# A change to a kernel

A Trainium2 kernel in raw Bass. Each change is traced through the code before it is run; then its result is given, and at the end why.

## The inputs

The reference program's inputs, by name, type and shape:

~~~text
dense_ctx: float32 [2048, 16]
ids: int32 [2048, 39]
tbl_0: float32 [1000, 32]
tbl_1: float32 [125000, 32]
tbl_2: float32 [12500, 32]
tbl_3: float32 [1250, 32]
tbl_4: float32 [1000, 32]
tbl_5: float32 [1250, 32]
tbl_6: float32 [125000, 32]
tbl_7: float32 [125000, 32]
tbl_8: float32 [1250, 32]
tbl_9: float32 [1250, 32]
tbl_10: float32 [1000, 32]
tbl_11: float32 [125000, 32]
tbl_12: float32 [1250, 32]
tbl_13: float32 [1000, 32]
tbl_14: float32 [125000, 32]
tbl_15: float32 [125000, 32]
tbl_16: float32 [1000, 32]
tbl_17: float32 [125000, 32]
tbl_18: float32 [1250, 32]
tbl_19: float32 [12500, 32]
tbl_20: float32 [1250, 32]
tbl_21: float32 [1250, 32]
tbl_22: float32 [1250, 32]
tbl_23: float32 [12500, 32]
tbl_24: float32 [12500, 32]
tbl_25: float32 [1250, 32]
tbl_26: float32 [1000, 32]
tbl_27: float32 [1250, 32]
tbl_28: float32 [1000, 32]
tbl_29: float32 [1000, 32]
tbl_30: float32 [12500, 32]
tbl_31: float32 [1250, 32]
tbl_32: float32 [12500, 32]
tbl_33: float32 [1250, 32]
tbl_34: float32 [1000, 32]
tbl_35: float32 [1000, 32]
tbl_36: float32 [1000, 32]
tbl_37: float32 [1250, 32]
tbl_38: float32 [1250, 32]
W_top1: float32 [208, 512]
b_top1: float32 [512]
W_top2: float32 [512, 256]
b_top2: float32 [256]
W_top3: float32 [256, 1]
L0_rec_W1: float32 [1521, 128]
L0_rec_W2: float32 [2496, 128]
~~~

## The kernel

This version passes the check below. Lines that stand in the diff are not repeated here, as marked.

~~~python
from contextlib import ExitStack
import concourse.bass as bass
from concourse import mybir
F32 = mybir.dt.float32
BF16 = mybir.dt.bfloat16
I32 = mybir.dt.int32
ALU = mybir.AluOpType
ACT = mybir.ActivationFunctionType
P = 128
F = 39
D = 32
Q = 4
HID = 64
FIN1 = 64
CONV2 = 128
B = 2048
TILES = B // P
PAIRS = TILES // 2
PLACES = 32
HALF = PLACES // 2
COLS = HALF * Q * D
THIRDS = 3
ROWS = THIRDS * F
PRODUCTS = [(0, 1), (1, 2), (1, 3), (0, 2), (2, 3), (0, 3)]
LAST_USE = {1: 3, 2: 5, 3: 6}
STEPS = len(PRODUCTS) + 1
LAST_AT = 64
LAST_SHIFT = LAST_AT % F
W1T = -(-F * F // P)
W1LAST = F * F - (W1T - 1) * P
FH = -(-F // 2)
GS = HID + F
GM = Q * F
GROUPS = [3, 3, 3, 3, 3, 1]
SPREAD = sum(GROUPS[:3])
ZRING = 3
AHEAD = 2
CRING = 4
DENSE = 16
T1 = 512
T2 = 256
ROTATION = [(0, 0, 0), (1, 4, 6), (3, 15, 14), (10, 20, 27)]
# ... lines 43 to 49 stand in the diff
        def sem(name):
            return ctx.enter_context(nc.semaphore(name))
        ids_tile = [sb(f"ids_tile{u}", [P, F], I32) for u in range(2)]
        emb = [sb(f"emb{u}", [P, F * D], F32) for u in range(2)]
# ... lines 54 to 60 stand in the diff
        arena = sb("arena", [P, 2 * FH * 2 * P], F32)
        gram2 = arena[:, 0:FH * 2 * P].rearrange("p (h b) -> p h b", h=FH)
        gram1 = arena[:, FH * 2 * P:2 * FH * 2 * P].rearrange("p (h b) -> p h b", h=FH)
        w_fin2 = sb("w_fin2", [P, FH, CONV2], F32)
# ... lines 65 to 71 stand in the diff
        wt3 = sb("wt3", [P, T2 // P], F32)
        bias1 = sb("bias1", [P, T1 // P], F32)
        bias2 = sb("bias2", [P, T2 // P], F32)
        y_col = sb("y_col", [P, TILES], F32)
        y_row = sb("y_row", [TILES, P], F32)
        n_fold = W1T * STEPS * P // 2
        n_w1p = W1T * 3 * HID // 2
        fold = arena[:, 0:n_fold].bitcast(BF16).rearrange("p (t c) -> p t c", t=W1T)
        w1_parts = arena[:, n_fold:n_fold + n_w1p].bitcast(BF16).rearrange("p (s t k) -> p s t k", s=3, t=W1T)
        o = n_fold + n_w1p
        w1_in = arena[:, o:o + W1T * HID].rearrange("p (t k) -> p t k", t=W1T)
        w1_rem = arena[:, o + W1T * HID:o + 2 * W1T * HID].rearrange("p (t k) -> p t k", t=W1T)
        act1 = [arena[:, u * 2048:(u + 1) * 2048].rearrange("p (m b) -> p m b", m=T1 // P) for u in range(2)]
        act2 = [arena[:, 4096 + u * 1024:4096 + (u + 1) * 1024].rearrange("p (m b) -> p m b", m=T2 // P)
                for u in range(2)]
# ... lines 87 to 95 stand in the diff
        moves_begun = sem("moves_begun")
        gathered = [sem(f"gathered{u}") for u in range(2)]
        consts_loaded = sem("consts_loaded")
        fold_loaded = sem("fold_loaded")
        w1_loaded = sem("w1_loaded")
        fin_loaded = sem("fin_loaded")
        mlp_loaded = sem("mlp_loaded")
        zeroed = sem("zeroed")
        w1_split = sem("w1_split")
        w_folded = sem("w_folded")
        w_ready = sem("w_ready")
        arena_zero = sem("arena_zero")
# ... lines 108 to 116 stand in the diff
        last_squared = sem("last_squared")
        hid_first = sem("hid_first")
        hid_steps = sem("hid_steps")
        hid_turned = sem("hid_turned")
        xdiag_ready = sem("xdiag_ready")
        gram_filled = sem("gram_filled")
        gram_out = sem("gram_out")
        fin_done = sem("fin_done")
        fin_half_out = sem("fin_half_out")
        fin_out = sem("fin_out")
        l1_done = sem("l1_done")
        l1_act = sem("l1_act")
        l1_act_v = sem("l1_act_v")
        l2_done = sem("l2_done")
        l2_act = sem("l2_act")
        y_done = sem("y_done")
        y_copied = sem("y_copied")
# ... lines 134 to 139 stand in the diff
            sp.dma_start(ids_tile[1][:, :], ids_t[1]).then_inc(ids_loaded[1], 16)
            sp.wait_ge(zeroed, 1)
            w1_hid = W1[0:(W1T - 1) * P, 0:HID].rearrange("(t p) k -> p t k", p=P)
            sp.dma_start(w1_in[:, 0:W1T - 1, :], w1_hid).then_inc(w1_loaded, 16)
            sp.dma_start(w1_in[0:W1LAST, W1T - 1, :], W1[(W1T - 1) * P:F * F, 0:HID]).then_inc(w1_loaded, 16)
            sp.dma_start(fold, fold_c).then_inc(fold_loaded, 16)
            sp.dma_start(identf[:, :], identf_c).then_inc(consts_loaded, 16)
            sp.dma_start(dense_in[:, :, :], dense.rearrange("(t p) c -> p t c", p=P)).then_inc(consts_loaded, 16)
            sp.wait_ge(zeroed, 3)
            sp.dma_start(w_fin2[:, 0:FH - 1, :],
                         W2[0:(FH - 1) * P, :].rearrange("(h p) n -> p h n", p=P)).then_inc(fin_loaded, 16)
            sp.dma_start(w_fin2[0:HID, FH - 1, :], W2[(FH - 1) * P:F * HID, :]).then_inc(fin_loaded, 16)
            w1_fin = W1[:, HID:HID + FIN1].rearrange("(i r) k -> r i k", r=F)
            for h in range(FH):
                sp.dma_start(w_fin1[0:F, h, :], w1_fin[:, 2 * h, :]).then_inc(fin_loaded, 16)
                if h < FH - 1:
                    sp.dma_start(w_fin1[64:64 + F, h, :], w1_fin[:, 2 * h + 1, :]).then_inc(fin_loaded, 16)
            with nc.allow_non_contiguous_dma(reason="a few hundred words"):
# ... lines 158 to 165 stand in the diff
                    back = STEPS * (chunk - 2) + LAST_USE[3] if u == 1 else STEPS * (chunk - 1) + LAST_USE[u - 1]
                    if not (isinstance(back, int) and back <= 0):
                        sp.wait_ge(multiplied, back)
                        sp.sem_inc(moves_begun, 1)
                    for g in range(THIRDS):
                        r = ROTATION[u][g]
                        sp.dma_start(x_moved[slot][g * F:(g + 1) * F, :],
                                     x_rows[k % 2][r:r + F, :]).then_inc(moved[slot], 16)
            def move_last(k, chunk):
                if not (isinstance(chunk, int) and chunk == 0):
                    sp.wait_ge(hid_steps, STEPS * chunk)
# ... lines 177 to 195 stand in the diff
            pair_body(PAIRS - 1, True)
            sp.wait_ge(multiplied, STEPS * 4 * PAIRS)
            sp.dma_start(wt1a[:, :], W_top1[FIN1:FIN1 + CONV2, :]).then_inc(mlp_loaded, 16)
            sp.dma_start(wt1b[0:FIN1, :], W_top1[0:FIN1, :]).then_inc(mlp_loaded, 16)
            sp.dma_start(wt1b[FIN1:FIN1 + DENSE, :],
                         W_top1[FIN1 + CONV2:FIN1 + CONV2 + DENSE, :]).then_inc(mlp_loaded, 16)
            sp.dma_start(wt2[:, :, :], W_top2.rearrange("(m p) n -> p m n", p=P)).then_inc(mlp_loaded, 16)
            sp.wait_ge(y_copied, 2)
            sp.dma_start(y_out.rearrange("(t p) c -> t (p c)", p=P), y_row[:, :]).then_inc(stored, 16)
            sp.wait_ge(stored, 16)
        @block.gpsimd
        def _(pool):
            def look_up(u):
                for f in range(F):
                    pool.indirect_dma_start(
                        out=emb[u][:, f * D:(f + 1) * D], out_offset=None, in_=tables[f],
                        in_offset=bass.IndirectOffsetOnAxis(ap=ids_tile[u][:, f:f + 1], axis=0),
                    ).then_inc(gathered[u], 16)
            for u in range(2):
                pool.wait_ge(ids_loaded[u], 16)
                look_up(u)
            with pool.Fori(0, PAIRS - 1) as p:
# ... lines 218 to 248 stand in the diff
                mm.then_inc(hid_steps, 1)
            def gram_group(k, j, chunk):
                if j == 0:
                    pe.wait_ge(hid_turned, 2 * chunk + 2)
# ... lines 253 to 295 stand in the diff
            pe.wait_ge(consts_loaded, 32)
            for t in range(TILES):
# ... lines 298 to 317 stand in the diff
                for m in range(T1 // P):
                    i = n * (T1 // P) + m
                    if i >= 4:
                        pe.wait_ge(l1_act if i % 2 == 0 else l1_act_v, (i - 4) // 2 + 1)
                    o1 = hidden[:, (i % 4) // 2, i % 2, :]
                    nc.tensor.matmul(o1, wt1a[:, m * P:(m + 1) * P], z_conv2[:, bs], start=True, stop=False)
                    nc.tensor.matmul(o1, wt1b[:, m * P:(m + 1) * P], z_rest[:, bs], start=False,
                                     stop=True).then_inc(l1_done, 1)
            def layer2(n):
                pe.wait_ge(l1_act, 2 * n + 2)
                pe.wait_ge(l1_act_v, 2 * n + 2)
                for m in range(T2 // P):
# ... lines 330 to 343 stand in the diff
            for n in range(NB):
                if n + 1 < NB:
                    layer1(n + 1)
                layer2(n)
                if n:
# ... lines 349 to 427 stand in the diff
                    act.wait_ge(l2_done, 2 * (n - 1))
                for m in range(0, T1 // P, 2):
                    i = n * (T1 // P) + m
                    act.wait_ge(l1_done, i + 1)
                    nc.scalar.activation(act1[n % 2][:, m, :], hidden[:, (i % 4) // 2, 0, :], ACT.Relu,
                                         bias=bias1[:, m:m + 1]).then_inc(l1_act, 1)
            NB = B // 512
            relu1(0)
            for n in range(NB):
                if n + 1 < NB:
                    relu1(n + 1)
                for m in range(T2 // P):
# ... lines 440 to 469 stand in the diff
                    return
                if t < 3:
# ... lines 472 to 478 stand in the diff
                def copy(u):
                    return x_moved[(3 * k + u - 1) % CRING][0:ROWS, :] if u else x_rows[k % 2][:, :]
                u, v = PRODUCTS[t]
                nc.vector.tensor_tensor(blocks[:, (6 * k + t) % ZRING, :], copy(u), copy(v),
                                        ALU.mult).then_inc(multiplied, 1)
            def turn_hidden(k, chunk):
                for kb in range(2):
                    if kb == 0:
                        dve.wait_ge(hid_first, chunk + 1)
                        if not (isinstance(chunk, int) and chunk < 4):
# ... lines 489 to 520 stand in the diff
            nc.vector.memset(xdiag[:, :, :], 0.0).then_inc(arena_zero, 1)
            dve.wait_ge(w1_loaded, 32)
            nc.vector.tensor_copy(w1_parts[:, 0], w1_in).then_inc(w1_split, 1)
            dve.wait_ge(w1_split, 1)
            nc.vector.tensor_tensor(w1_rem, w1_in, w1_parts[:, 0], ALU.subtract).then_inc(w1_split, 1)
            dve.wait_ge(w1_split, 2)
            nc.vector.tensor_copy(w1_parts[:, 1], w1_rem).then_inc(w1_split, 1)
            dve.wait_ge(w1_split, 3)
            nc.vector.tensor_tensor(w1_in, w1_rem, w1_parts[:, 1], ALU.subtract).then_inc(w1_split, 1)
# ... lines 530 to 550 stand in the diff
            with dve.Fori(1, PAIRS - 1) as p:
# ... lines 552 to 558 stand in the diff
                    dve.wait_ge(l2_done, 2 * (n - 1))
                for m in range(1, T1 // P, 2):
                    i = n * (T1 // P) + m
                    dve.wait_ge(l1_done, i + 1)
# ... lines 563 to 572 stand in the diff
    def pair(i, j, column):
        fold[i * F + j, column] = fold[j * F + i, column] = 1
    for t, (u, v) in enumerate(PRODUCTS):
        for g in range(THIRDS):
            for i in range(F):
                pair((i + ROTATION[u][g]) % F, (i + ROTATION[v][g]) % F, t * P + g * F + i)
    for i in range(F):
        pair(i, i, (STEPS - 1) * P + i)
        pair((LAST_SHIFT + i) % F, (LAST_SHIFT + i + LEFT) % F, (STEPS - 1) * P + LAST_AT + i)
    fold = np.ascontiguousarray(fold.reshape(W1T, P, STEPS * P).transpose(1, 0, 2))
    return fold, np.eye(P, dtype="float32")
def kernel(**inputs):
    import numpy as np
    import concourse.bacc as bacc
    from concourse.bass_utils import run_bass_kernel_spmd
    nc = bacc.Bacc("TRN2", target_bir_lowering=False, num_devices=1)
    fold, identf = constants()
    arrays = {n: np.ascontiguousarray(inputs[n]) for n in
              ["dense_ctx", "ids", *[f"tbl_{f}" for f in range(F)], "W_top1", "b_top1", "W_top2", "b_top2",
               "W_top3", "L0_rec_W1", "L0_rec_W2"]}
    arrays |= {"fold": fold, "identf": identf}
    arrays = {f"in_{n}": a for n, a in arrays.items()}
# ... lines 595 to 602 stand in the diff
~~~

## The check

Each version is built for the chip and then run in the instruction-level simulator with its race detector on. The run must end, and the outputs must be finite and agree with the reference within bounds. A version can fail by a data race, a semaphore race, a deadlock, NaN or inf, wrong values, a read of memory that it has not written, or a refusal by the build. The simulator fills memory that was never written with NaN and refuses most reads of bytes that still belong to an earlier tile.

## Change 1, to the kernel above

~~~diff
--- before.py
+++ after.py
@@ -43,7 +43,7 @@
 LEFT, = set(range(1, F // 2 + 1)) - {min((ROTATION[v][g] - ROTATION[u][g]) % F, (ROTATION[u][g] - ROTATION[v][g]) % F)
                                      for u, v in PRODUCTS for g in range(THIRDS)}
 def build(nc, dense, ids, tables, W_top1, b_top1, W_top2, b_top2, W_top3, W1, W2,
-          fold_c, identf_c, y_out):
+          fold_c, identf_c, turning, y_out):
     with ExitStack() as ctx:
         def sb(name, shape, dt):
             return ctx.enter_context(nc.sbuf_tensor(name, shape, dt))
@@ -54,7 +54,6 @@
         gst = [sb(f"gst{u}", [P, PLACES, GS], F32) for u in range(2)]
         x_rows = [sb(f"x_rows{u}", [ROWS, COLS], F32) for u in range(2)]
         x_moved = [sb(f"x_moved{u}", [P, COLS], F32) for u in range(CRING)]
-        x_thrice = sb("x_thrice", [P, HALF // 2, THIRDS, F], F32)
         blocks = sb("blocks", [ROWS, ZRING, COLS], F32)
         last = sb("last", [LAST_AT + F, COLS], F32)
         xdiag = sb("xdiag", [P, HALF, GM], F32)
@@ -65,7 +64,7 @@
         w_fin1 = sb("w_fin1", [P, FH, FIN1], F32)
         w_pairs = sb("w_pairs", [P, STEPS, HID], F32)
         identf = sb("identf", [P, P], F32)
-        fin_half = sb("fin_half", [FIN1, 2 * P], F32)
+        fin_half = sb("fin_half", [FIN1, P], F32)
         z_conv2 = sb("z_conv2", [P, B], F32)
         z_rest = sb("z_rest", [FIN1 + DENSE, B], F32)
         dense_in = sb("dense_in", [P, TILES, DENSE], F32)
@@ -87,9 +86,11 @@
         wt1a = x_moved[0][0:CONV2, 0:T1]
         wt1b = x_moved[0][0:FIN1 + DENSE, T1:2 * T1]
         wt2 = x_moved[0][:, 2 * T1:2 * T1 + T1 // P * T2].rearrange("p (m n) -> p m n", n=T2)
-        turned = ctx.enter_context(nc.psum_tensor("turned", [P, 1024], F32))
         hidden = ctx.enter_context(nc.psum_tensor("hidden", [P, 2, 2, 512], F32))
-        gram = ctx.enter_context(nc.psum_tensor("gram", [P, 512], F32))
+        gram = ctx.enter_context(nc.psum_tensor("gram", [P, 2, 512], F32))
+        fin = ctx.enter_context(nc.psum_tensor("fin", [P, 512], F32))
+        fin_conv2 = fin[:, 0:P]
+        fin_final1 = fin[:, P:2 * P]
         misc = ctx.enter_context(nc.psum_tensor("misc", [P, 512], F32))
         ids_loaded = [sem(f"ids_loaded{u}") for u in range(2)]
         tiles_begun = sem("tiles_begun")
@@ -108,9 +109,9 @@
         dense_turned = sem("dense_turned")
         dense_ready = sem("dense_ready")
         xt_ready = sem("xt_ready")
-        thrice_ready = sem("thrice_ready")
-        x_turned = sem("x_turned")
-        x_ready = sem("x_ready")
+        spilled = [sem(f"spilled{u}") for u in range(2)]
+        turned = [sem(f"turned{u}") for u in range(2)]
+        tripled = [sem(f"tripled{u}") for u in range(2)]
         moved = [sem(f"moved{u}") for u in range(CRING)]
         last_moved = sem("last_moved")
         multiplied = sem("multiplied")
@@ -134,6 +135,8 @@
         stored = sem("stored")
         ids_t = ids.rearrange("(t p) f -> t p f", p=P)
         block = ctx.enter_context(nc.Block())
+        def turns(k, p):
+            return 16 * (2 * p + k // 2 + 1)
         @block.sync
         def _(sp):
             sp.dma_start(ids_tile[0][:, :], ids_t[0]).then_inc(ids_loaded[0], 16)
@@ -158,8 +161,26 @@
                 sp.dma_start(wt3[:, :], W_top3.rearrange("(m p) n -> p (m n)", p=P)).then_inc(mlp_loaded, 16)
                 sp.dma_start(bias1[:, :], b_top1.rearrange("(m p) -> p m", p=P)).then_inc(mlp_loaded, 16)
                 sp.dma_start(bias2[:, :], b_top2.rearrange("(m p) -> p m", p=P)).then_inc(mlp_loaded, 16)
-            def move_copies(k, chunk):
-                sp.wait_ge(x_ready, 2 * chunk + 2)
+            def spill(u, times, wait=True):
+                sp.wait_ge(gathered[u], 16 * F * times)
+                sp.sem_inc(moves_begun, 1)
+                sp.dma_start(turning[u], emb[u][:, :]).then_inc(spilled[u], 16)
+            def turn_rows(k, chunk, p):
+                u = k // 2 % 2
+                sp.wait_ge(spilled[u], 16 * (p + 1 + k // 4))
+                if not (isinstance(chunk, int) and chunk < 2):
+                    sp.wait_ge(multiplied, STEPS * (chunk - 1))
+                    sp.wait_ge(last_squared, chunk - 1)
+                    sp.sem_inc(moves_begun, 1)
+                x_t = turning[u].rearrange("(s h) (f d) -> h f s d", h=2, d=D)
+                sp.dma_start(x_rows[k % 2][0:F, :].rearrange("f (s d) -> f s d", d=D),
+                             x_t[k % 2]).then_inc(turned[k % 2], 16)
+            def move_copies(k, chunk, p):
+                sp.wait_ge(turned[k % 2], turns(k, p))
+                for g in range(1, THIRDS):
+                    sp.dma_start(x_rows[k % 2][g * F:(g + 1) * F, :],
+                                 x_rows[k % 2][0:F, :]).then_inc(tripled[k % 2], 16)
+                sp.wait_ge(tripled[k % 2], 2 * turns(k, p))
                 sp.sem_inc(moves_begun, 1)
                 for u in range(1, 4):
                     slot = (3 * k + u - 1) % CRING
@@ -177,19 +198,30 @@
                     sp.sem_inc(moves_begun, 1)
                 r = (LAST_SHIFT + LEFT) % F
                 sp.dma_start(last[LAST_AT:LAST_AT + F, :], x_rows[k % 2][r:r + F, :]).then_inc(last_moved, 16)
+            def next_ids(u, p):
+                sp.dma_start(ids_tile[u][:, :],
+                             ids_t[bass.ds(2 * p + 2 + u, 1)].rearrange("o p f -> (o p) f")
+                             ).then_inc(ids_loaded[u], 16)
             def pair_body(p, last_pair):
-                if not last_pair:
-                    for u in range(2):
-                        sp.wait_ge(gathered[u], 16 * F * (p + 1))
-                        sp.sem_inc(moves_begun, 1)
-                        sp.dma_start(ids_tile[u][:, :],
-                                     ids_t[bass.ds(2 * p + 2 + u, 1)].rearrange("o p f -> (o p) f")
-                                     ).then_inc(ids_loaded[u], 16)
                 for k in range(4):
-                    move_last(k, 4 * p + k)
+                    chunk = 4 * p + k
+                    move_last(k, chunk)
+                    if k == 0:
+                        if not last_pair:
+                            next_ids(0, p)
+                        spill(1, p + 1)
+                        if not last_pair:
+                            next_ids(1, p)
+                    if k == 2 and not last_pair:
+                        spill(0, p + 2)
                     if not (last_pair and k == 3):
-                        move_copies(k + 1, 4 * p + k + 1)
-            move_copies(0, 0)
+                        move_copies(k + 1, chunk + 1, p)
+                    if not (last_pair and k >= 2):
+                        turn_rows(k + 2, chunk + 2, p)
+            spill(0, 1)
+            turn_rows(0, 0, 0)
+            move_copies(0, 0, 0)
+            turn_rows(1, 1, 0)
             pair_body(0, False)
             with sp.Fori(1, PAIRS - 1) as p:
                 pair_body(p, False)
@@ -218,31 +250,24 @@
                 for u in range(2):
                     pool.wait_ge(ids_loaded[u], 16 * (p + 2))
                     pool.wait_ge(xt_ready, 2 * p + u + 1)
+                    pool.wait_ge(spilled[u], 16 * (p + 1))
                     pool.sem_inc(tiles_begun, 1)
                     look_up(u)
         @block.tensor
         def _(pe):
-            def turn_x_rows(half, chunk):
-                pe.wait_ge(thrice_ready, 2 * chunk + half + 1)
-                if half or not (isinstance(chunk, int) and chunk == 0):
-                    pe.wait_ge(x_ready, 2 * chunk + half)
-                for r in range(HALF // 2):
-                    mm = nc.tensor.transpose(turned[0:ROWS, r * P:(r + 1) * P],
-                                             x_thrice[:, r, :, :].rearrange("p g f -> p (g f)"), identf[:, :])
-                mm.then_inc(x_turned, 1)
             def hidden_step(k, t, chunk):
                 pe.wait_ge(multiplied, STEPS * chunk + t + 1)
                 if t == STEPS - 1:
                     pe.wait_ge(last_squared, chunk + 1)
                 rows = ROWS if t < STEPS - 1 else LAST_AT + F
                 block = blocks[:, (6 * k + t) % ZRING, :] if t < STEPS - 1 else last[:, :]
-                block = block.rearrange("p (r q d) -> p r q d", q=Q, d=D)
+                block = block.rearrange("p (q c) -> p q c", q=Q)
                 for kb in range(2):
                     if t == 0 and not (isinstance(chunk, int) and chunk < 2):
                         pe.wait_ge(hid_turned, 2 * chunk - 3 + kb)
                     for q in range(Q):
                         mm = nc.tensor.matmul(hidden[32 * q:32 * q + 32, k % 2, kb, :],
-                                              w_pairs[0:rows, t, kb * 32:(kb + 1) * 32], block[:, :, q, :],
+                                              w_pairs[0:rows, t, kb * 32:(kb + 1) * 32], block[:, q, :],
                                               start=(t == 0), stop=(t == STEPS - 1))
                     if t == STEPS - 1 and kb == 0:
                         mm.then_inc(hid_first, 1)
@@ -253,43 +278,50 @@
                 if j in (0, 3):
                     pe.wait_ge(xdiag_ready, 2 * chunk + 1 + j // 3)
                 group = len(GROUPS) * chunk + j
-                if not (isinstance(group, int) and group == 0):
-                    pe.wait_ge(gram_out, group)
+                if not (isinstance(group, int) and group < 2):
+                    pe.wait_ge(gram_out, group - 1)
                 for r in range(GROUPS[j]):
                     place = sum(GROUPS[:j]) + r
-                    mm = nc.tensor.matmul(gram[0:GS, r * GM:(r + 1) * GM],
-                                          gst[k // 2][:, (k % 2) * HALF + place, 0:GS],
+                    mm = nc.tensor.matmul(gram[0:GS, j % 2, r * GM:(r + 1) * GM],
+                                          gst[k // 2][:, 2 * place + k % 2, 0:GS],
                                           xdiag[:, place, :], start=True, stop=True)
                 mm.then_inc(gram_filled, 1)
-            def final_sums(pair):
-                pe.wait_ge(gram_out, 4 * len(GROUPS) * (pair + 1))
-                for h in range(FH):
-                    mm = nc.tensor.matmul(misc[:, 0:2 * P], w_fin2[:, h, :], gram2[:, h, :],
-                                          start=(h == 0), stop=(h == FH - 1))
-                for h in range(FH):
-                    c = h % 2
-                    mm = nc.tensor.matmul(misc[64 * c:64 * c + 64, 2 * P:4 * P], w_fin1[0:64 + F, h, :],
-                                          gram1[0:64 + F, h, :], start=(h < 2), stop=(h >= FH - 2))
-                mm.then_inc(fin_done, 1)
-            def pair_body(p, first, last_pair):
+            def final_sums(t, parity, tile):
+                if t == 0:
+                    pe.wait_ge(gram_out, 2 * len(GROUPS) * (tile + 1))
+                    if not (isinstance(tile, int) and tile == 0):
+                        pe.wait_ge(fin_out, 2 * tile)
+                cols = slice(parity * P, (parity + 1) * P)
+                for n in range(2 * FH * t // STEPS, 2 * FH * (t + 1) // STEPS):
+                    h = n // 2
+                    if n % 2 == 0:
+                        mm = nc.tensor.matmul(fin_conv2, w_fin2[:, h, :], gram2[:, h, cols],
+                                              start=(h == 0), stop=(h == FH - 1))
+                    else:
+                        c = h % 2
+                        mm = nc.tensor.matmul(fin_final1[64 * c:64 * c + 64, :], w_fin1[0:64 + F, h, :],
+                                              gram1[0:64 + F, h, cols], start=(h < 2), stop=(h >= FH - 2))
+                if t == STEPS - 1:
+                    mm.then_inc(fin_done, 1)
+            def pair_body(p, first):
                 for k in range(4):
                     chunk = 4 * p + k
                     for t in range(STEPS):
                         hidden_step(k, t, chunk)
-                        if t < len(GROUPS) and (k or not first):
-                            gram_group((k - 1) % 4, t, chunk - 1)
-                        if t in (1, 2) and not (last_pair and k == 3):
-                            turn_x_rows(t - 1, chunk + 1)
-                        if t == STEPS - 1 and k == 0 and not first:
-                            final_sums(p - 1)
-                        if t == 2 and k == 1 and not first:
-                            pe.wait_ge(fin_out, 2 * p)
+                        if t and (k or not first):
+                            gram_group((k - 1) % 4, t - 1, chunk - 1)
+                        if k == 1 and not first:
+                            final_sums(t, 1, 2 * p - 1)
+                        if k == 3:
+                            if first and t == 0:
+                                pe.wait_ge(fin_loaded, 16 * (2 + F))
+                            final_sums(t, 0, 2 * p)
             pe.wait_ge(w1_split, 5)
             pe.wait_ge(fold_loaded, 16)
             for m in range(STEPS):
                 for s in range(3):
                     for r in range(W1T):
-                        mm = nc.tensor.matmul(gram[:, m * HID:(m + 1) * HID], fold[:, r, m * P:(m + 1) * P],
+                        mm = nc.tensor.matmul(misc[:, m * HID:(m + 1) * HID], fold[:, r, m * P:(m + 1) * P],
                                               w1_parts[:, s, r, :], start=(s == 0 and r == 0),
                                               stop=(s == 2 and r == W1T - 1))
             mm.then_inc(w_folded, 1)
@@ -298,20 +330,17 @@
                 mm = nc.tensor.transpose(hidden[0:DENSE, t // 8, t // 4 % 2, (t % 4) * P:(t % 4 + 1) * P],
                                          dense_in[:, t, :], identf[:, :])
             mm.then_inc(dense_turned, 1)
-            turn_x_rows(0, 0)
-            turn_x_rows(1, 0)
             pe.wait_ge(dense_ready, 1)
             pe.wait_ge(w_ready, 1)
-            pair_body(0, True, False)
-            pe.wait_ge(fin_loaded, 16 * (2 + F))
-            with pe.Fori(1, PAIRS - 1) as p:
-                pair_body(p, False, False)
-            pair_body(PAIRS - 1, False, True)
+            pair_body(0, True)
+            with pe.Fori(1, PAIRS) as p:
+                pair_body(p, False)
             for j in range(len(GROUPS)):
                 gram_group(3, j, 4 * PAIRS - 1)
-            final_sums(PAIRS - 1)
+            for t in range(STEPS):
+                final_sums(t, 1, TILES - 1)
             pe.wait_ge(mlp_loaded, 16 * 7)
-            pe.wait_ge(fin_out, 2 * PAIRS)
+            pe.wait_ge(fin_out, 2 * TILES)
             NB = B // 512
             def layer1(n):
                 bs = slice(n * 512, (n + 1) * 512)
@@ -330,14 +359,14 @@
                     if n:
                         pe.wait_ge(l2_act, 2 * (n - 1) + m + 1)
                     for c in range(T1 // P):
-                        mm = nc.tensor.matmul(turned[:, m * 512:(m + 1) * 512], wt2[:, c, m * P:(m + 1) * P], act1[n % 2][:, c, :],
+                        mm = nc.tensor.matmul(gram[:, m, :], wt2[:, c, m * P:(m + 1) * P], act1[n % 2][:, c, :],
                                               start=(c == 0), stop=(c == T1 // P - 1))
                     mm.then_inc(l2_done, 1)
             def layer3(n):
                 pe.wait_ge(l2_act, 2 * n + 2)
                 for t in range(4):
                     for c in range(T2 // P):
-                        mm = nc.tensor.matmul(gram[:, 4 * n + t:4 * n + t + 1], act2[n % 2][:, c, t * P:(t + 1) * P],
+                        mm = nc.tensor.matmul(misc[:, 4 * n + t:4 * n + t + 1], act2[n % 2][:, c, t * P:(t + 1) * P],
                                               wt3[:, c:c + 1], start=(c == 0), stop=(c == T2 // P - 1))
                 mm.then_inc(y_done, 1)
             layer1(0)
@@ -349,79 +378,65 @@
                     layer3(n - 1)
             layer3(NB - 1)
             pe.wait_ge(y_copied, 1)
-            nc.tensor.transpose(misc[0:TILES, 0:P], y_col[:, :], identf[:, :]).then_inc(y_done, 1)
+            nc.tensor.transpose(fin[0:TILES, 0:P], y_col[:, :], identf[:, :]).then_inc(y_done, 1)
         @block.scalar
         def _(act):
-            def copy_x_rows(k, half, chunk):
-                act.wait_ge(x_turned, 2 * chunk + half + 1)
-                if half == 0 and not (isinstance(chunk, int) and chunk < 2):
-                    act.wait_ge(multiplied, STEPS * (chunk - 1))
-                    act.wait_ge(last_squared, chunk - 1)
-                nc.scalar.activation(x_rows[k % 2][:, half * 1024:(half + 1) * 1024], turned[0:ROWS, :],
-                                     ACT.Copy).then_inc(x_ready, 1)
-            def square_last(k, chunk):
-                act.wait_ge(x_ready, 2 * chunk + 2)
+            def square_last(k, chunk, p):
+                act.wait_ge(turned[k % 2], turns(k, p))
                 if not (isinstance(chunk, int) and chunk == 0):
                     act.wait_ge(hid_steps, STEPS * chunk)
                 nc.scalar.activation(last[0:F, :], x_rows[k % 2][0:F, :], ACT.Square).then_inc(last_squared, 1)
-            def spread_x(k, part, chunk):
+            def spread_x(k, part, chunk, tile):
                 places = slice(0, SPREAD) if part == 0 else slice(SPREAD, HALF)
                 if part == 0 and k % 2 == 0:
-                    act.wait_ge(xt_ready, tile_of(chunk) + 1)
+                    act.wait_ge(xt_ready, tile + 1)
                 if not (isinstance(chunk, int) and chunk == 0):
                     act.wait_ge(gram_filled, len(GROUPS) * (chunk - 1) + 3 * (part + 1))
-                r0 = (k % 2) * HALF
                 for q in range(Q):
                     rows = slice(32 * q, 32 * q + 32)
                     op = nc.scalar.activation(
                         xdiag[rows, places, q * F:(q + 1) * F],
-                        gst[k // 2][rows, r0 + places.start:r0 + places.stop, HID:GS], ACT.Copy)
+                        gst[k // 2][rows, 2 * places.start + k % 2:2 * places.stop:2, HID:GS], ACT.Copy)
                 op.then_inc(xdiag_ready, 1)
-            def gram_copy(k, j, chunk):
+            def gram_copy(k, j, chunk, tile):
                 act.wait_ge(gram_filled, len(GROUPS) * chunk + j + 1)
-                if k == 0 and j == 0 and not (isinstance(chunk, int) and chunk == 0):
-                    act.wait_ge(fin_done, pair_now[0])
+                if k % 2 == 0 and j == 0 and not (isinstance(tile, int) and tile < 2):
+                    act.wait_ge(fin_done, tile - 1)
                 n = GROUPS[j] * Q
                 col = k * HALF * Q + sum(GROUPS[:j]) * Q
-                g = gram[:, 0:n * F].rearrange("p (b i) -> p i b", i=F)
+                g = gram[:, j % 2, 0:n * F].rearrange("p (b i) -> p i b", i=F)
                 nc.scalar.activation(gram2[0:HID, :, col:col + n], g[0:HID, 0::2, :], ACT.Copy)
                 nc.scalar.activation(gram2[HID:P, 0:FH - 1, col:col + n], g[0:HID, 1::2, :], ACT.Copy)
                 nc.scalar.activation(gram1[0:F, :, col:col + n], g[HID:GS, 0::2, :], ACT.Copy)
                 nc.scalar.activation(gram1[64:64 + F, 0:FH - 1, col:col + n], g[HID:GS, 1::2, :],
                                      ACT.Copy).then_inc(gram_out, 1)
-            def fin_half_copy(pair):
-                act.wait_ge(fin_done, pair + 1)
-                nc.scalar.activation(fin_half[:, :], misc[64:128, 2 * P:4 * P], ACT.Copy).then_inc(fin_half_out, 1)
-            pair_now = [0]
-            def tile_of(chunk):
-                return 2 * pair_now[0] + tile_in_pair[0]
-            tile_in_pair = [0]
-            def pair_body(p, first, last_pair):
-                pair_now[0] = p
+            def fin_half_copy(tile):
+                act.wait_ge(fin_done, tile + 1)
+                if not (isinstance(tile, int) and tile == 0):
+                    act.wait_ge(fin_out, 2 * tile - 1)
+                nc.scalar.activation(fin_half[:, :], fin_final1[64:128, :], ACT.Copy).then_inc(fin_half_out, 1)
+            def pair_body(p, first):
                 for k in range(4):
-                    tile_in_pair[0] = k // 2
                     chunk = 4 * p + k
                     for t in range(STEPS):
                         if t == 0:
-                            square_last(k, chunk)
-                        if t < len(GROUPS) and (k or not first):
-                            gram_copy((k - 1) % 4, t, chunk - 1)
-                        if t in (1, 2) and not (last_pair and k == 3):
-                            copy_x_rows(k + 1, t - 1, chunk + 1)
-                        if t in (2, 5):
-                            spread_x(k, t // 3, chunk)
-                        if t == STEPS - 1 and k == 0 and not first:
-                            fin_half_copy(p - 1)
-            copy_x_rows(0, 0, 0)
-            copy_x_rows(0, 1, 0)
+                            square_last(k, chunk, p)
+                            if k == 0 and not first:
+                                fin_half_copy(2 * p - 2)
+                            if k == 2 and not first:
+                                fin_half_copy(2 * p - 1)
+                        elif k or not first:
+                            gram_copy((k - 1) % 4, t - 1, chunk - 1, 2 * p + (k - 1) // 2)
+                        if t in (4, 6):
+                            spread_x(k, t // 2 - 2, chunk, 2 * p + k // 2)
             act.wait_ge(arena_zero, 4)
-            pair_body(0, True, False)
-            with act.Fori(1, PAIRS - 1) as p:
-                pair_body(p, False, False)
-            pair_body(PAIRS - 1, False, True)
+            pair_body(0, True)
+            with act.Fori(1, PAIRS) as p:
+                pair_body(p, False)
+            fin_half_copy(TILES - 2)
             for j in range(len(GROUPS)):
-                gram_copy(3, j, 4 * PAIRS - 1)
-            fin_half_copy(PAIRS - 1)
+                gram_copy(3, j, 4 * PAIRS - 1, TILES - 1)
+            fin_half_copy(TILES - 1)
             act.wait_ge(mlp_loaded, 16 * 7)
             def relu1(n):
                 if n >= 2:
@@ -440,30 +455,19 @@
                     act.wait_ge(l2_done, 2 * n + m + 1)
                     if n >= 2:
                         act.wait_ge(y_done, n - 1)
-                    nc.scalar.activation(act2[n % 2][:, m, :], turned[:, m * 512:(m + 1) * 512], ACT.Relu,
+                    nc.scalar.activation(act2[n % 2][:, m, :], gram[:, m, :], ACT.Relu,
                                          bias=bias2[:, m:m + 1]).then_inc(l2_act, 1)
         @block.vector
         def _(dve):
-            pair_now = [0]
             def turn_x(tile, u, times):
                 dve.wait_ge(gathered[u], 16 * F * times)
                 if not (isinstance(tile, int) and tile < 2):
                     dve.wait_ge(gram_filled, 2 * len(GROUPS) * (tile - 1))
                 nc.vector.transpose(gst[u][:, :, HID:GS].rearrange("p r f -> p f r"),
                                     emb[u][:, :].rearrange("p (f d) -> p f d", d=D)).then_inc(xt_ready, 1)
-            def thrice(k, half, chunk):
-                if half == 0 and k % 2 == 0:
-                    dve.wait_ge(xt_ready, xt_count[0])
-                if half or not (isinstance(chunk, int) and chunk == 0):
-                    dve.wait_ge(x_turned, 2 * chunk + half)
-                r0 = (k % 2) * HALF + half * (HALF // 2)
-                x8 = gst[k // 2 % 2][:, r0:r0 + HALF // 2, HID:GS]
-                nc.vector.tensor_copy(x_thrice[:, :, :, :],
-                                      x8.unsqueeze(2).to_broadcast([P, HALF // 2, THIRDS, F])).then_inc(thrice_ready, 1)
             def multiply(k, t, chunk, p):
                 if t == STEPS - 1:
                     dve.wait_ge(last_moved, 16 * (chunk + 1))
-                    dve.wait_ge(x_ready, 2 * chunk + 2)
                     rows = slice(LAST_AT, LAST_AT + F)
                     nc.vector.tensor_tensor(last[rows, :], x_rows[k % 2][rows, :], last[rows, :],
                                             ALU.mult).then_inc(multiplied, 1)
@@ -472,7 +476,7 @@
                     n = 3 * k + t
                     dve.wait_ge(moved[n % CRING], 16 * THIRDS * (3 * p + n // CRING + 1))
                 if t == 0:
-                    dve.wait_ge(x_ready, 2 * chunk + 2)
+                    dve.wait_ge(tripled[k % 2], 2 * turns(k, p))
                 if not (isinstance(chunk, int) and 6 * chunk + t < ZRING):
                     back = STEPS * chunk + t - ZRING + 1 if t >= ZRING else STEPS * (chunk - 1) + t + 6 - ZRING + 1
                     dve.wait_ge(hid_steps, back)
@@ -489,32 +493,27 @@
                             dve.wait_ge(gram_filled, len(GROUPS) * (chunk - 3))
                     else:
                         dve.wait_ge(hid_steps, STEPS * (chunk + 1))
-                    r0 = (k % 2) * HALF
-                    nc.vector.transpose(gst[k // 2][:, r0:r0 + HALF, kb * 32:(kb + 1) * 32],
+                    nc.vector.transpose(gst[k // 2][:, k % 2::2, kb * 32:(kb + 1) * 32],
                                         hidden[:, k % 2, kb, :].rearrange("p (r d) -> p r d", d=D)).then_inc(hid_turned, 1)
-            def final_copy(pair):
-                dve.wait_ge(fin_half_out, pair + 1)
-                cols = bass.ds(pair * 2 * P, 2 * P)
-                nc.vector.tensor_tensor(z_rest[0:FIN1, cols], misc[0:FIN1, 2 * P:4 * P], fin_half[:, :],
+            def final_copy(tile):
+                dve.wait_ge(fin_half_out, tile + 1)
+                cols = bass.ds(tile * P, P)
+                nc.vector.tensor_tensor(z_rest[0:FIN1, cols], fin_final1[0:FIN1, :], fin_half[:, :],
                                         ALU.add).then_inc(fin_out, 1)
-                nc.vector.tensor_scalar(z_conv2[:, cols], misc[:, 0:2 * P], 1.0, None, ALU.mult).then_inc(fin_out, 1)
-            xt_count = [1]
+                nc.vector.tensor_scalar(z_conv2[:, cols], fin_conv2, 1.0, None, ALU.mult).then_inc(fin_out, 1)
             def pair_body(p, first, last_pair):
                 for k in range(4):
                     chunk = 4 * p + k
                     for t in range(STEPS):
-                        kk, tt = (k, t + AHEAD) if t + AHEAD < STEPS else (k + 1, t + AHEAD - STEPS)
                         if t == 0 and (k or not first):
                             turn_hidden((k - 1) % 4, chunk - 1)
-                        if t == 0 and k % 2 and not (last_pair and k == 3):
-                            turn_x(2 * p + (k + 1) // 2, (k + 1) // 2 % 2, p + 1 + (k == 3))
-                            xt_count[0] = 2 * p + (k + 1) // 2 + 1
-                        if t in (0, 1) and not (last_pair and k == 3):
-                            thrice(k + 1, t, chunk + 1)
+                        kk, tt = (k, t + AHEAD) if t + AHEAD < STEPS else (k + 1, t + AHEAD - STEPS)
                         if not (last_pair and kk == 4):
                             multiply(kk, tt, 4 * p + kk, p)
-                        if t == STEPS - 1 and k == 0 and not first:
-                            final_copy(p - 1)
+                        if t == 0 and k % 2 == 0:
+                            turn_x(2 * p + k // 2, k // 2, p + 1)
+                        if t == 1 and k % 2 == 0 and not first:
+                            final_copy(2 * p - 2 + k // 2)
             nc.vector.memset(w1_in[96:P, W1T - 1, :], 0.0).then_inc(zeroed, 1)
             nc.vector.memset(w_fin2[:, FH - 1, :], 0.0).then_inc(zeroed, 1)
             nc.vector.memset(w_fin1[:, :, :], 0.0).then_inc(zeroed, 1)
@@ -530,21 +529,18 @@
             dve.wait_ge(w1_split, 4)
             nc.vector.tensor_copy(w1_parts[:, 2], w1_in).then_inc(w1_split, 1)
             dve.wait_ge(w_folded, 1)
-            nc.vector.tensor_copy(w_pairs[:, :, :], gram[:, 0:STEPS * HID].rearrange("p (m k) -> p m k", k=HID)
+            nc.vector.tensor_copy(w_pairs[:, :, :], misc[:, 0:STEPS * HID].rearrange("p (m k) -> p m k", k=HID)
                                   ).then_inc(w_ready, 1)
             dve.wait_ge(dense_turned, 1)
             for t in range(TILES):
                 op = nc.vector.tensor_copy(
-                    z_rest[FIN1:FIN1 + DENSE, t * P:(t + 1) * P].rearrange("p (r q) -> p q r", q=Q),
-                    hidden[0:DENSE, t // 8, t // 4 % 2, (t % 4) * P:(t % 4 + 1) * P].rearrange("p (q r) -> p q r", q=Q))
+                    z_rest[FIN1:FIN1 + DENSE, t * P:(t + 1) * P].rearrange("p (h r q) -> p q r h", h=2, q=Q),
+                    hidden[0:DENSE, t // 8, t // 4 % 2, (t % 4) * P:(t % 4 + 1) * P].rearrange("p (q r h) -> p q r h", q=Q, h=2))
             op.then_inc(dense_ready, 1)
             dve.wait_ge(w1_split, 5)
             nc.vector.memset(arena[:, 0:FH * 2 * P], 0.0).then_inc(arena_zero, 1)
             nc.vector.memset(arena[:, FH * 2 * P:2 * FH * 2 * P], 0.0).then_inc(arena_zero, 1)
             nc.vector.memset(last[:, :], 0.0).then_inc(arena_zero, 1)
-            turn_x(0, 0, 1)
-            thrice(0, 0, 0)
-            thrice(0, 1, 0)
             for t in range(AHEAD):
                 multiply(0, t, 0, 0)
             pair_body(0, True, False)
@@ -552,7 +548,8 @@
                 pair_body(p, False, False)
             pair_body(PAIRS - 1, False, True)
             turn_hidden(3, 4 * PAIRS - 1)
-            final_copy(PAIRS - 1)
+            final_copy(TILES - 2)
+            final_copy(TILES - 1)
             dve.wait_ge(mlp_loaded, 16 * 7)
             for n in range(B // 512):
                 if n >= 2:
@@ -563,10 +560,10 @@
                     nc.vector.tensor_scalar(act1[n % 2][:, m, :], hidden[:, (i % 4) // 2, 1, :],
                                             bias1[:, m:m + 1], 0.0, ALU.add, ALU.max).then_inc(l1_act_v, 1)
             dve.wait_ge(y_done, B // 512)
-            nc.vector.tensor_copy(y_col[:, :], gram[:, 0:TILES]).then_inc(y_copied, 1)
+            nc.vector.tensor_copy(y_col[:, :], misc[:, 0:TILES]).then_inc(y_copied, 1)
             dve.wait_ge(y_done, B // 512 + 1)
-            nc.vector.tensor_copy(y_row[:, :].rearrange("t (q r) -> t q r", q=Q),
-                                  misc[0:TILES, 0:P].rearrange("t (r q) -> t q r", q=Q)).then_inc(y_copied, 1)
+            nc.vector.tensor_copy(y_row[:, :].rearrange("t (q r h) -> t q r h", q=Q, h=2),
+                                  fin[0:TILES, 0:P].rearrange("t (h r q) -> t q r h", h=2, q=Q)).then_inc(y_copied, 1)
 def constants():
     import numpy as np
     fold = np.zeros((W1T * P, STEPS * P), "bfloat16")
@@ -595,8 +592,9 @@
     d = {n: nc.dram_tensor(n, a.shape, mybir.dt.from_np(a.dtype), kind="ExternalInput").ap()
          for n, a in arrays.items()}
     y = nc.dram_tensor("out_y", (B, 1), F32, kind="ExternalOutput").ap()
+    turning = nc.dram_tensor("turning", (2, P, F * D), F32, kind="Internal").ap()
     build(nc, d["in_dense_ctx"], d["in_ids"], [d[f"in_tbl_{f}"] for f in range(F)], d["in_W_top1"], d["in_b_top1"],
           d["in_W_top2"], d["in_b_top2"], d["in_W_top3"], d["in_L0_rec_W1"], d["in_L0_rec_W2"],
-          d["in_fold"], d["in_identf"], y)
+          d["in_fold"], d["in_identf"], turning, y)
     r = run_bass_kernel_spmd(nc, [arrays], core_ids=[0])
     return r.results[0]["out_y"]
~~~

### Trace

1. Hunks in order.
- `build` gains the DRAM tensor `turning`. `x_thrice` goes, and `fin_half` shrinks to [64, 128].
- PSUM: `turned` (2 banks) goes, `gram` becomes 2 banks, and `fin` (1 bank) holds `fin_conv2` at columns 0:128 and `fin_final1` at columns 128:256.
- Semaphores `thrice_ready`, `x_turned`, `x_ready` are replaced by `spilled`, `turned`, `tripled`.
- SP: `spill`, `turn_rows`, a new `move_copies`, and `next_ids`. Pool gains a wait on `spilled`.
- PE: row turns removed, `block` layout changed, `gram` ring of 2, and `final_sums` per tile, spread over the seven steps.
- ACT: `square_last`, `spread_x`, `gram_copy`, `fin_half_copy` re-indexed.
- DVE: `thrice` removed, `turn_x` and `final_copy` moved, strided `gst`, new dense and y orders.
- Host: `turning` is allocated Internal.

2. Space. PSUM: `hidden` 4 banks + `gram` 2 + `fin` 1 + `misc` 1 = 8 banks, exactly the bank count. `misc` holds the fold: 7*64 = 448 columns, within 512. SBUF only shrinks.

3. Is `turning` written before it is read, and not overwritten early? `spill(0, 1)` waits for `gathered[0]` 624, and `turn_rows(0,0,0)` waits `spilled[0]` 16. In trip p, `turn_rows(k+2)` for k=2 asks `16*(p+1+1)`, and `spill(0, p+2)` stands before it. At that point the old readers (chunks 4p and 4p+1) have been waited for by `turned` in `move_copies`. `turning[1]` is respilled at k=0, after chunk 4p-1's `turned` wait. Pool overwrites `emb[u]` only after `spilled[u] >= 16*(p+1)` and `xt_ready`. Ordered.

4. Are the `turned` counts right? `turns(k,p)=16*(2p+k//2+1)`: chunk 0 gives 16, chunk 1 gives 16 on the other semaphore, chunk 4 called as k=4, p=0 gives 48, the third even chunk. The last chunk 31 (k=3, p=7) gives 256, the sixteenth odd one. `tripled` is twice that, with two DMAs each. Overwrite of `x_rows[k%2]` at chunk c waits `multiplied` 7(c-1) and `last_squared` c-1, which cover chunk c-2; its outgoing copies were consumed by those multiplies. Rows 39:117 have a writer before `moved` copies and before `multiply` at t=0.

5. Can SP stall the chain? In body k it waits `multiplied` 7*(chunk+1) for `turn_rows(k+2)`. That needs `multiply(k,6)`, which needs `last_moved`, issued earlier by `move_last(k)`. DVE issues it at t=4 of body k, before `multiply(k+1,0)`, whose row copies were issued by `move_copies(k+1)`. The chain goes forward. `spill(0,p+2)` needs Pool, which needs `xt_ready` 2p+1 from `turn_x` at k=0. No cycle appears.

6. `gst` layout. `turn_rows` splits partition as 2s+h, so chunk parity h holds s = 16q+r, and `(q c)` sends quarter q to partitions 32q. `turn_x` puts partition 32q+j at place j, and the code reads place 2r+h with `k % 2::2`. These agree, as do the dense and y orders `(h r q)`.

7. Gram ring. Group g waits `gram_out` g-1, so group g-2 is copied before bank `j % 2` is reused; six groups per chunk keep the parity across chunks. `gram_copy` for tile T waits `fin_done` T-1, so tile T-2, the former owner of those columns, has been summed.

8. `fin` handshakes. Tile 2p-2 is summed at k=3 of trip p-1, ACT copies at k=0, and DVE adds at k=0, t=1. Tile 2p-1 is summed at k=1 after `fin_out` 2(2p-1). Tile 2p at k=3 waits `fin_out` 4p, supplied by DVE at k=2. The chain closes, and no reader meets a PE write in this bank.

9. Accumulation inside `fin`. The old code ran all `fin_conv2`-type matmuls, then all final1 ones. Now `n` alternates: even n is `fin_conv2` with `start=(h == 0)`, odd n is `fin_final1` with `start=(h < 2)`. Both column ranges lie in one 2 KiB bank. Does the second start disturb the first sum? The Trainium skill's PSUM page says a first-of-group matmul clears the written-bits of the whole bank over the quadrants it writes, and a later non-start matmul overwrites where the bit is clear.

10. By hand, 2*20 = 40 matmuls; step t=0 runs n = 0..4.
- n=0: h=0 conv2, start, partitions 0:128, holds term 0.
- n=1: h=0 final1, start, partitions 0:64; clears the bits of conv2 columns in quadrants 0 and 1.
- n=2: h=1 conv2, no start: partitions 0:64 overwrite, term 0 lost; partitions 64:128 add, terms 0+1.
- n=3: h=1 final1, start, partitions 64:128; clears quadrants 2 and 3.
- n=4: h=2 conv2: partitions 64:128 overwrite, terms 0 and 1 lost; partitions 0:64 add.
No later start occurs until the next tile. So `z_conv2` lacks h=0 in its lower half and h=0,1 in its upper half, for every tile. The final1 halves keep their sums, since each start clears only its own quadrants after conv2's start.

11. Could this be masked? Terms h=0 and 1 carry real `w_fin2` rows and `gram2` products of fields 0 to 3, and `z_conv2` feeds `layer1` directly. The data stay finite. The other interleaved accumulations, in `hidden`, use separate quadrants per q and separate banks per kb, so they are untouched. Nothing else in `fin` starts between tiles.

12. Weighing: the traced waits, indices and space close. The lost partial sums follow from PE program order alone, so on a chip they occur on every schedule and raise no error by themselves. The forecast is finite but wrong outputs; a lesser possibility is an ordering fault in lines left out.

Verdict before the run: it gives wrong values (chance of passing: 5 in 100).

### Result

The version failed with a data race.

~~~text
RaceCondition: Single-core race (core 0)
WRITE(last) without proper synchronization with prior op WRITE(last) which is DVE instruction #29, but this WRITE is only synchronized with DVE instructions through #3. The current op is SDMA packets on HWDGE queue of SP (qSPDynamicHW) engines 0,1,2,3,4,5,6,7,8,9,10,11,12 (#65 on engine 0).
Prior Instruction I-3075 : DVE Memset out=[dt.float32@last_set:[[2048, 103], [1, 2048]]] mode=Const constant=0  update:S[arena_zero]++1
Current Instruction I-126 :  SP DMACopy out=[dt.float32@last_set+131072:[[2048, 39], [1, 2048]]] in=[dt.float32@x_rows0_set+6144:[[2048, 39], [1, 2048]]] queue=qSPDynamicHW mode=Copy oob_is_err=True cce_op=AluOpType.bypass single_packet=False ant_dge_precooked=False  update:S[last_moved]+=16
~~~

## Trying a fix

The message sets the DVE memset of `last` (I-3075, the fourth `arena_zero` increment) against SP's `last_moved` DMA (I-126), the static chunk 0 call of `move_last`. DVE instruction #29 is the memset, while SP is ordered only through #3. The old `move_copies(0, 0)` waited for `x_ready`, which came through ACT and PE from the DVE's `thrice`, after the memset. The new prologue waits only for `gathered`, `spilled`, `turned` and `tripled`, none of which needs that memset. SP must wait for `arena_zero` 4 before the first `move_last`; ACT already does. Separately, the lost sums found by steps 9 and 10 remain: `final_sums` interleaves groups in one bank. Finishing all `fin_conv2` matmuls before the `fin_final1` ones restores the old order and keeps the spread.

~~~diff
--- before.py
+++ after.py
@@ -223,4 +223,5 @@
             move_copies(0, 0, 0)
             turn_rows(1, 1, 0)
+            sp.wait_ge(arena_zero, 4)
             pair_body(0, False)
             with sp.Fori(1, PAIRS - 1) as p:
@@ -294,6 +295,6 @@
                 cols = slice(parity * P, (parity + 1) * P)
                 for n in range(2 * FH * t // STEPS, 2 * FH * (t + 1) // STEPS):
-                    h = n // 2
-                    if n % 2 == 0:
+                    h = n % FH
+                    if n < FH:
                         mm = nc.tensor.matmul(fin_conv2, w_fin2[:, h, :], gram2[:, h, cols],
                                               start=(h == 0), stop=(h == FH - 1))
~~~

The fourth `arena_zero` increment is the memset itself, and every load the DVE needs to reach it is issued by SP earlier, so the wait orders the write without a cycle. The 40 matmuls still span seven steps; `fin_conv2` is complete at n=19, before a `fin_final1` start clears bits. Remaining risks are that `fin_half_copy` asks for `fin_out` at least -1 in its first loop trip, and faults the early stop hid. A pass is more likely than not. Chance of passing: 77 in 100.

The patched version stopped with an error in the simulator.

~~~text
ValueError: sem-ge-reg wait on semaphore #140 (fin_out) compares with register Activation_tmp_2703 = -1, which the hardware reads as unsigned 4294967295. A wait value must be between 0 and 2147483647.
~~~

### A second try, on top of the first

The reported race on `last` is gone, so the first patch mended it, and a fault it hid now shows: the -1 wait named as a risk. ACT's `with act.Fori(1, PAIRS) as p` calls `fin_half_copy(2 * p - 2)`. At p=1 the tile is 0 but held in a register, so `isinstance(tile, int)` is false and the guard does not skip the wait. `2 * tile - 1` then gives -1, the value in the message for `fin_out`. The changed line `act.wait_ge(fin_out, 2 * tile - 1)` set it off. A repair must keep the count at 0 or more and still cover the previous tile's read of `fin_half`. `2 * tile` does both, counting both `final_copy` increments of every earlier tile. No other printed wait in the loops goes negative at its first trip.

~~~diff
--- before.py
+++ after.py
@@ -415,5 +415,5 @@
                 act.wait_ge(fin_done, tile + 1)
                 if not (isinstance(tile, int) and tile == 0):
-                    act.wait_ge(fin_out, 2 * tile - 1)
+                    act.wait_ge(fin_out, 2 * tile)
                 nc.scalar.activation(fin_half[:, :], fin_final1[64:128, :], ACT.Copy).then_inc(fin_half_out, 1)
             def pair_body(p, first):
~~~

At p=1 the wait becomes 0 and holds at once. For later tiles the PE has already waited for `fin_out` at `2 * tile` before it sums that tile, so `fin_done` at `tile + 1` implies the new count, and no new deadlock is possible. The second pair and later ones may not have been exercised yet, so a hidden race or a wrong value there is the main risk. Chance of passing: 80 in 100.

The patched version passed the check.

The run confirms the three edits together, in the simulator's schedule and not on a chip. The reordering of `final_sums` was never run alone, so the lost sums stay a finding by hand. The patch cures the faults; it gives up the alternation of `fin_conv2` and `fin_final1`. The previous tile's read of `fin_half` has to be ordered, but ACT's wait on `fin_out` is not needed for it: `fin_done` at `tile + 1` implies it, so that wait could be deleted.

## Why change 1 failed

A write must be ordered after another engine's earlier write of the same bytes by a chain of waits or a barrier. Before the change the removed row-turning chain supplied that order by accident; no wait on SP named the clearing of `last`, though ACT had one.

A chip could be harmed too (not run): the memset stands behind `w_folded` and `dense_turned`, which the new SP path does not wait for. A late memset would zero the moved rows and lose that product in chunk 0.

The second fault is the one in the second message: a wait value held in a register must be between 0 and 2147483647, and Python's tile guard cannot drop a loop's first trip. By the message the hardware reads -1 as 4294967295, a count that `fin_out`, which ends at 32, never reaches.

The trace in hindsight. No step visited the clearing of `last`. Steps 3 to 5 checked the new handshakes, the reuse of their buffers and the forward chain; none asked what else the deleted `sp.wait_ge(x_ready, 2 * chunk + 2)` ordered. Step 5 used `move_last(k)` as already issued without tracing its first trip, where `if not (isinstance(chunk, int) and chunk == 0)` leaves no wait. ACT's `act.wait_ge(arena_zero, 4)`, with no counterpart on SP, would have shown the gap.

Step 8 followed the `fin` handshakes for a general p and did not put p=1 into ACT's wait, which gives a negative count, so its "The chain closes" is false. Step 12's claim that the traced waits close is therefore too wide, and the ordering fault it placed in lines left out stands in printed ones.

Steps 9 and 10 hold by recount and by the Trainium skill's PSUM page. The race stopped the first run before PE reached these matmuls, and the patched version no longer has the interleaved starts, so no run showed their effect.

To carry over. When a change removes a chain of semaphores through several engines, list every earlier read and write that the chain ordered, one-time memsets included, and check the later accesses of the same bytes by the engine that lost the wait, beginning with the first one that no other wait guards. Put the first trip's index into every wait count inside a loop, since a Python guard does not act on a register.
